# A change to a kernel

A Trainium2 kernel in raw Bass. Each change is traced through the code before it is run; then its result is given, and at the end why.

## The inputs

From the reference program:

~~~python
kernel_name = 'mk_sandwich_d2_jaxref_r8_f2eb36'
~~~

The reference program's inputs, by name, type and shape:

~~~text
L0_attn_hidden: float32 [8, 512, 128]
L0_attn_Wk: float32 [32, 128]
L0_attn_Wv: float32 [32, 128]
L0_attn_Wq: float32 [32, 128]
L0_attn_Wo: float32 [128, 32]
L0_attn_ckw: float32 [32, 4]
L0_attn_ckb: float32 [32]
L0_attn_cvw: float32 [32, 4]
L0_attn_cvb: float32 [32]
L0_attn_cqw: float32 [32, 4]
L0_attn_cqb: float32 [32]
L0_attn_mW1: float32 [32, 32]
L0_attn_mW2: float32 [32, 32]
L0_attn_aW: float32 [32, 128]
L0_attn_ab: float32 [32]
L0_attn_eW: float32 [32, 128]
L0_attn_eb: float32 [32]
L0_attn_tW: float32 [32, 128]
L0_attn_tb: float32 [32]
L0_attn_norm_g: float32 [128]
L0_attn_gW: float32 [128, 128]
L0_attn_gb: float32 [128]
L0_ffn_gate_w: float32 [8, 128]
L0_ffn_beta: float32 [8]
L0_ffn_gate_proj_w: float32 [8, 128, 256]
L0_ffn_up_proj_w: float32 [8, 128, 256]
L0_ffn_down_proj_w: float32 [8, 256, 128]
L0_ffn_shared_gate_w: float32 [1, 128, 256]
L0_ffn_shared_up_w: float32 [1, 128, 256]
L0_ffn_shared_down_w: float32 [1, 256, 128]
L1_attn_gamma: float32 [128]
L1_attn_beta: float32 [128]
L1_attn_W_in: float32 [256, 128]
L1_attn_conv_w: float32 [128, 1, 3]
L1_attn_W_x: float32 [32, 128]
L1_attn_W_dt: float32 [128, 128]
L1_attn_b_dt: float32 [128]
L1_attn_A_log: float32 [128, 16]
L1_attn_D_param: float32 [128]
L1_attn_W_out: float32 [128, 128]
L1_ffn_ln_gamma: float32 [128]
L1_ffn_ln_beta: float32 [128]
L1_ffn_router_w: float32 [8, 128]
L1_ffn_gate_up_w: float32 [8, 512, 128]
L1_ffn_down_w: float32 [8, 128, 256]
~~~

## The kernel

This version passes the check below. Parts that the changes do not touch are left out, as marked.

~~~python
from contextlib import ExitStack, contextmanager
import numpy as np
import concourse.bass as bass
from concourse import mybir
F32 = mybir.dt.float32
BF16 = mybir.dt.bfloat16
I32 = mybir.dt.int32
ALU = mybir.AluOpType
ACT = mybir.ActivationFunctionType
AX = mybir.AxisListType.X
P = 128
BATCH, SEQ, H = 8, 512, 128
# ... lines 13 to 15 left out
GROUPS, B4 = 2, 4
D = 32
CHUNK = 64
CHUNKS = SEQ // CHUNK
# ... lines 20 to 26 left out
PARTS = [
    ("proj", 6 * D), ("gate", H), ("gate_b", H), ("norm_g", H), ("wo", B4 * H),
    ("conv_w", 12), ("conv_b", 3), ("bias3", 3), ("mem", 2 * D),
# ... lines 30 to 32 left out
    ("ident", P), ("quad", P), ("neg_i", CHUNK), ("mean_bd", P), ("mean_sel", B4 * 64),
# ... lines 34 to 36 left out
AT = {}
# ... lines 38 to 42 left out
class Count:
    def __init__(self):
        self.base, self.k = 0, 0
    def one(self):
        self.k += 1
        return 1
    @property
    def now(self):
        return self.base + self.k
    @contextmanager
    def loop(self, eng, n, per):
        start = self.now
        with eng.Fori(0, n) as i:
            self.base, self.k = start + i * per, 0
# ... lines 57 to 63 stand in the diff
    with ctx:
        def sb(name, shape, dt=F32):
            return ctx.enter_context(nc.sbuf_tensor(name, shape, dt))
        def sem(name):
            return ctx.enter_context(nc.semaphore(name))
        xres = sb("xres", [P, TILES, H])
        pk = sb("pk", [P, PACKED])
        def par(name, a=0, b=None):
            at, width = AT[name]
            return pk[:, at + a:at + (width if b is None else b)]
# ... lines 74 to 78 left out
        def carve(name, shape, dt=F32):
            n = int(np.prod(shape[1:])) // (2 if dt == BF16 else 1)
            a = scratch[:, carved[0]:carved[0] + n]
            carved[0] += n
            assert carved[0] <= SCRATCH, (name, carved[0])
            if dt != F32:
                a = a.bitcast(dt)
            axes = " ".join(f"a{k}" for k in range(1, len(shape)))
            if len(shape) == 2:
                return a
            return a.rearrange(f"p ({axes}) -> p {axes}", **{f"a{k}": shape[k] for k in range(1, len(shape))})
# ... lines 90 to 99 left out
        bank = ctx.enter_context(nc.psum_tensor("bank", [P, 8, 512], F32))
        S = {}
        def sg(name):
            if name not in S:
                S[name] = sem(name)
# ... lines 105 to 110 stand in the diff
            s = st[:, lo:hi, :]
            nc.vector.tensor_tensor(lnt[:, 0, 0:n], s[:, :, 1], s[:, :, 4], ALU.add).then_inc(v_step, cv.one())
            nc.vector.tensor_tensor(lnt[:, 1, 0:n], s[:, :, 1], s[:, :, 4], ALU.subtract).then_inc(v_step, cv.one())
            nc.vector.tensor_tensor(lnt[:, 2, 0:n], s[:, :, 2], s[:, :, 5], ALU.add).then_inc(v_step, cv.one())
            v.wait_ge(v_step, cv.now)
# ... lines 116 to 119 left out
            v.wait_ge(v_step, cv.now)
            if twice:
                nc.vector.tensor_tensor(var[:, lo:hi], lnt[:, 1, 0:n], lnt[:, 2, 0:n], ALU.add).then_inc(v_step, cv.one())
                v.wait_ge(v_step, cv.now)
# ... lines 124 to 163 left out
        def prep_gpsimd(pool):
            nc.gpsimd.memset(zeros[:, :], 0.0).then_inc(sg("zeros_ready"), 1)
            nc.gpsimd.memset(pow_c[:, :], -0.5).then_inc(p_step, cp.one())
            pool.wait_ge(p_step, cp.now)
            rsqrts(0, 16)
            rsqrts(16, 32)
        def prep_vector(v):
# ... lines 171 to 176 left out
            for g in range(GROUPS):
# ... lines 178 to 180 left out
                v.wait_ge(v_step, cv.now)
                moments(v, g * 16, g * 16 + 16)
            v.wait_ge(sg("rstd_ready"), 2)
            with cv.loop(v, GROUPS, 9) as g:
                def gate_add(b4):
                    v.wait_ge(sg("gt_done"), g * B4 + b4 + 1)
                    nc.vector.tensor_tensor(
                        gate_t[:, bass.ds(g * 16 + b4 * TPB, TPB), :],
                        bank[:, GB, :].rearrange("p (j c) -> p j c", j=TPB),
                        gb_n[:, None, :].broadcast_to([P, TPB, H]), ALU.add).then_inc(sg("gt_free"), 1)
                for b4 in range(B4):
                    v.wait_ge(sg("xn_free"), g * B4 + b4 + 1)
                    for j in range(TPB):
                        t = g * 16 + b4 * TPB + j
                        i = nc.vector.tensor_scalar(xn[:, b4 % 2, j, :], xres[:, t, :], mean[:, bass.ds(t, 1)],
                                                    rstd[:, bass.ds(t, 1)], ALU.subtract, ALU.mult)
                    i.then_inc(sg("xn_ready"), 1)
                    if b4 >= 1:
                        gate_add(b4 - 1)
                gate_add(B4 - 1)
                v.wait_ge(sg("pre_ready"), g + 1)
                for tap in range(4):
                    for kind in range(3):
                        src = pre[:, kind, tap:tap + SEQ]
                        dst = kvq[:, kind, g, :]
                        w = par("conv_w", kind * 4 + tap, kind * 4 + tap + 1)
                        if tap == 0:
                            i = nc.vector.tensor_scalar(dst, src, w, par("conv_b", kind, kind + 1), ALU.mult, ALU.add)
                        else:
                            i = nc.vector.scalar_tensor_tensor(dst, src, w, dst, ALU.mult, ALU.add)
                        if tap < 3:
                            i.then_inc(v_step, cv.one())
                    if tap < 3:
                        v.wait_ge(v_step, cv.now)
# ... lines 215 to 219 left out
            starts = lambda a: a.rearrange("p (c t) -> p c t", t=CHUNK)[:, :, 0:1]
# ... lines 221 to 228 left out
            v.wait_ge(v_step, cv.now)
            nc.vector.tensor_copy(starts(tmp(2)), starts(tmp(0))).then_inc(v_step, cv.one())
            nc.vector.tensor_copy(starts(tmp(3)), starts(tmp(1))).then_inc(v_step, cv.one())
            v.wait_ge(v_step, cv.now)
            nc.vector.memset(starts(tmp(0)), 0.0).then_inc(v_step, cv.one())
            nc.vector.memset(starts(tmp(1)), 0.0).then_inc(v_step, cv.one())
            v.wait_ge(v_step, cv.now)
            nc.vector.tensor_tensor_scan(flat(e_st), tmp(0), tmp(2), 0.0, ALU.mult, ALU.add).then_inc(v_step, cv.one())
            nc.vector.tensor_tensor_scan(flat(w_st), tmp(1), tmp(3), 0.0, ALU.mult, ALU.add).then_inc(v_step, cv.one())
            v.wait_ge(v_step, cv.now)
            nc.vector.tensor_tensor_scan(flat(b_st), tmp(1), flat(e_st), 0.0, ALU.mult, ALU.add).then_inc(v_step, cv.one())
            v.wait_ge(v_step, cv.now)
# ... lines 241 to 244 left out
            v.wait_ge(v_step, cv.now)
# ... lines 246 to 249 left out
            nc.vector.scalar_tensor_tensor(
                yco.rearrange("p (c t) -> p c t", t=CHUNK),
                bank[:, 4:8, :].rearrange("p b n -> p (b n)").rearrange("p (c t) -> p c t", t=CHUNK), 0.1,
                par("neg_i")[:, None, :].broadcast_to([P, 4 * CHUNKS, CHUNK]),
                ALU.mult, ALU.mult).then_inc(v_step, cv.one())
            v.wait_ge(v_step, cv.now)
            nc.vector.tensor_tensor_scan(xco, eta_c, yco, 0.0, ALU.mult, ALU.add).then_inc(v_step, cv.one())
            v.wait_ge(v_step, cv.now)
            nc.vector.tensor_tensor_scan(yco, keep_c, xco, 0.0, ALU.mult, ALU.add).then_inc(sg("coef_ready"), 1)
        def prep_tensor(pe):
# ... lines 260 to 263 left out
            with pe.Fori(0, GROUPS) as g:
                for b4 in range(B4):
                    u = g * B4 + b4
                    pe.wait_ge(sg("xn_ready"), u + 1)
                    for j in range(TPB):
                        i = nc.tensor.transpose(bank[:, TB, j * P:(j + 1) * P], xn[:, b4 % 2, j, :], ident)
# ... lines 270 to 272 left out
                    for j in range(TPB):
                        i = nc.tensor.matmul(bank[:, GB, j * H:(j + 1) * H], xT[:, b4 % 2, j * P:(j + 1) * P],
                                             gw_n[:, :], start=True, stop=True)
                    i.then_inc(sg("gt_done"), 1)
                    if b4 == 0:
                        pe.wait_ge(sg("kinds_free"), g + 1)
                    for kind in range(6):
                        i = nc.tensor.matmul(bank[D * b4:D * b4 + D, 2 + kind, :], par("proj", kind * D, kind * D + D),
                                             xT[:, b4 % 2, :], start=True, stop=True)
# ... lines 282 to 284 left out
            for k, s in enumerate((sge, sga)):
# ... lines 286 to 288 left out
            def spread(s, at):
                for b4 in range(B4):
                    for g in range(GROUPS):
                        i = nc.tensor.matmul(bank[64 * g:64 * g + 64, at + b4, :], par("mean_sel", b4 * 64, b4 * 64 + 64),
# ... lines 293 to 300 left out
        def prep_scalar(act):
# ... lines 302 to 305 left out
            for n in range(2):
                for h in range(HALVES):
                    act.dma_start(rows_d[n][h].rearrange("(s p) c -> p s c", p=P),
                                  zeros[:, None, :].broadcast_to([P, HALF_SLOTS, H])).then_inc(sg("zeroed"), 16)
            act.wait_ge(sg("packed_in"), 16)
            act.wait_ge(sg("pre_zero"), 1)
            with act.Fori(0, GROUPS) as g:
                for b4 in range(B4):
                    u = g * B4 + b4
                    act.wait_ge(sg("xn_free"), u + 3)
                    act.wait_ge(sg("xT_free"), u + 1)
                    nc.scalar.activation(xT[:, b4 % 2, :], bank[:, TB, :], ACT.Identity).then_inc(sg("xT_ready"), 1)
                act.wait_ge(sg("xT_free"), g * B4 + B4 + 2)
                act.wait_ge(sg("pre_free"), g + 1)
                for kind in range(3):
                    i = nc.scalar.activation(pre[:, kind, 3:3 + SEQ], bank[:, 2 + kind, :], ACT.Identity)
                i.then_inc(sg("pre_ready"), 1)
                nc.scalar.activation(sga[:, g, :], bank[:, 5, :], ACT.Sigmoid, bias=par("bias3", 0, 1))
                nc.scalar.activation(sge[:, g, :], bank[:, 6, :], ACT.Sigmoid, bias=par("bias3", 1, 2))
                nc.scalar.activation(tabs[:, g, :], bank[:, 7, :], ACT.Abs, bias=par("bias3", 2, 3))
                nc.scalar.activation(tlin[:, g, :], bank[:, 7, :], ACT.Identity,
# ... lines 327 to 329 left out
            act.wait_ge(a_step, ca.now)
            nc.scalar.activation(tabs[:, :, :], tabs[:, :, :], ACT.Ln, bias=1.0).then_inc(sg("theta_parts"), 1)
        ks = carve("ks", [P, 2, GROUPS, CHUNK])
        vs = carve("vs", [P, 2, GROUPS, CHUNK])
        qx = carve("qx", [P, 2, GROUPS, B4, CHUNK])
        qa = carve("qa", [P, 2, GROUPS, CHUNK])
        qb = carve("qb", [P, 2, GROUPS, CHUNK])
        kh = carve("kh", [P, 2, P])
        vt = carve("vt", [P, P])
# ... lines 339 to 345 stand in the diff
        sig = carve("sig", [P, P])
        dsilu = carve("dsilu", [P, P])
        hT = carve("hT", [P, 2, GROUPS, CHUNK])
        eT = carve("eT", [P, GROUPS, CHUNK])
        p1 = carve("p1", [P, B4, CHUNK])
        p2 = carve("p2", [P, B4, CHUNK])
        sig2 = carve("sig2", [P, GROUPS, CHUNK])
        h2 = carve("h2", [P, GROUPS, CHUNK])
        h2x = carve("h2x", [P, GROUPS, B4, CHUNK])
        h2a = carve("h2a", [P, GROUPS, CHUNK])
        h2b = carve("h2b", [P, GROUPS, CHUNK])
        wc = carve("wc", [P, GROUPS, 2, D])
        sc = carve("sc", [P, GROUPS, 2, D])
        sd = carve("sd", [P, GROUPS, 2, D])
        wx = carve("wx", [P, 2, GROUPS * 2, B4, D])
# ... lines 361 to 370 stand in the diff
            return bass.ds(i * CHUNK, CHUNK)
        def expand(dst, src):
            return nc.vector.tensor_tensor(
                dst, src[:, :, :, :].rearrange("p g k d -> p (g k) d")[:, :, None, :].broadcast_to([P, 4, B4, D]),
                quad4[:, None, :, :].broadcast_to([P, 4, B4, D]), ALU.mult)
# ... lines 376 to 382 left out
        def recur_gpsimd(pool):
            pool.wait_ge(sg("coef_ready"), 1)
            def stage(i, p):
                nc.gpsimd.tensor_copy(ks[:, p], kvq[:, 0, :, at(i)])
                nc.gpsimd.tensor_copy(vs[:, p], kvq[:, 1, :, at(i)])
                for g in range(GROUPS):
                    nc.gpsimd.tensor_tensor(qx[:, p, g], kvq[:, 2, g, at(i)][:, None, :].broadcast_to([P, B4, CHUNK]),
                                            quad_t.broadcast_to([P, B4, CHUNK]), ALU.mult)
                nc.gpsimd.tensor_tensor(qa[:, p], kvq[:, 2, :, at(i)], w_st[:, :, at(i)], ALU.mult)
                nc.gpsimd.tensor_tensor(qb[:, p], kvq[:, 2, :, at(i)], b_st[:, :, at(i)],
                                        ALU.mult).then_inc(sg("staged"), 1)
            def step(i, p, chain, back):
                if back:
                    pool.wait_ge(sg("h2_ready"), i)
                    nc.gpsimd.tensor_tensor(h2a[:, :, :], h2[:, :, :], w_st[:, :, at(i - 1)], ALU.mult)
                    nc.gpsimd.tensor_tensor(h2b[:, :, :], h2[:, :, :], b_st[:, :, at(i - 1)],
                                            ALU.mult).then_inc(sg("h2ab"), 1)
# ... lines 400 to 411 stand in the diff
                    if back:
                        pool.wait_ge(sg("r1_done"), i)
                    stage(i + 1, 1 - p)
                step(i, p, chain, back)
# ... lines 416 to 421 stand in the diff
                    nc.scalar.activation(sig[:, :], bank[:, A_B, 0:P], ACT.Sigmoid).then_inc(sg("sig_ready"), 1)
# ... lines 423 to 449 stand in the diff
                nc.vector.tensor_copy(wc[:, g], par("mem").rearrange("p (k d) -> p k d", k=2)).then_inc(v_step, cv.one())
            nc.vector.memset(sc[:, :, :, :], 0.0).then_inc(v_step, cv.one())
            v.wait_ge(v_step, cv.now)
# ... lines 453 to 524 stand in the diff
                expand(wx[:, 1 - p], wc).then_inc(sg("wx_ready"), 1)
                for g in range(GROUPS):
                    nc.vector.scalar_tensor_tensor(sc[:, g], sc[:, g], last(e_st, g), fresh(g, 0),
                                                   ALU.mult, ALU.add).then_inc(v_step, cv.one())
                v.wait_ge(v_step, cv.now)
# ... lines 530 to 544 stand in the diff
                step(2 * r + 2, 0, True, True)
            step(CHUNKS - 1, 1, True, True)
            step(CHUNKS, 0, False, True)
# ... lines 548 to 572 stand in the diff
                    pe.wait_ge(sg("wx_ready"), i + 1)
                    for g in range(GROUPS):
                        j = nc.tensor.matmul(bank[64 * g:64 * g + 64, A_B, 0:P], ks[:, p, g, :], w(p, g, 0),
                                             start=True, stop=True)
                    j.then_inc(sg("a_done"), 1)
                    for k, src in enumerate((ks, vs)):
# ... lines 579 to 593 stand in the diff
                                             start=True, stop=True)
# ... lines 595 to 607 stand in the diff
                        j = nc.tensor.matmul(bank[64 * g:64 * g + 64, PD_B, P:2 * P], eT[:, g, :], w2x[:, p, g, :],
# ... lines 609 to 626 stand in the diff
                            for b4 in range(B4):
                                j = nc.tensor.matmul(
                                    bank[D * b4:D * b4 + D, G_B + g, 64 * k:64 * k + 64],
# ... lines 630 to 635 stand in the diff
            for n in range(GROUPS * TPB):
                g, j = divmod(n, TPB)
                if n >= 2:
                    pe.wait_ge(sg("o_read"), n - 1)
                nc.tensor.matmul(bank[:, n % 2, :], ret[:, g, j * P:(j + 1) * P], par("wo"),
                                 start=True, stop=True).then_inc(sg("o_done"), 1)
        tiles = lambda a: a[:, :].rearrange("p (t c) -> p t c", t=TILES)
# ... lines 643 to 645 left out
        def post_scalar(act):
            o5 = o_all.rearrange("p (g b j) c -> p g b j c", g=GROUPS, b=B4)
            for n in range(GROUPS * TPB):
                g, j = divmod(n, TPB)
                act.wait_ge(sg("o_done"), n + 1)
                src = bank[:, n % 2, :].rearrange("p (b c) -> p b c", b=B4)
                nc.scalar.activation(o5[:, g, :, j, :], src, ACT.Identity)
# ... lines 653 to 655 left out
        def post_vector(v):
            s4 = st[:, :, 0].rearrange("p (g b j) -> p g b j", g=GROUPS, b=B4)
            for n in range(GROUPS * TPB):
                g, j = divmod(n, TPB)
                v.wait_ge(sg("o_read"), n + 1)
                nc.vector.tensor_reduce(s4[:, g, :, j], o_sq[:, n % 2, :].rearrange("p (b c) -> p b c", b=B4),
                                        AX, ALU.add).then_inc(sg("sq_read"), 1)
# ... lines 663 to 665 left out
            v.wait_ge(sg("rstd_ready"), n_asked[0])
            def gated(b):
                for t in range(b * TPB, (b + 1) * TPB):
                    i = nc.vector.scalar_tensor_tensor(o_all[:, t, :], o_all[:, t, :], rstd[:, t:t + 1],
                                                       gate_t[:, t, :], ALU.mult, ALU.mult)
# ... lines 671 to 679 stand in the diff
            vdo(v, i)
        def flow_vector(v, src, finish, twice, follow, lag):
            branch, fresh = {}, {}
            for s in range(BATCH + 2 + lag):
# ... lines 684 to 686 left out
                if 0 <= s - 1 < BATCH:
# ... lines 688 to 690 left out
                    for t in range(b * TPB, (b + 1) * TPB):
                        i = nc.vector.tensor_scalar(src[:, t, :], src[:, t, :], mean[:, t:t + 1], rstd[:, t:t + 1],
                                                    ALU.subtract, ALU.mult)
                    vdo(v, i)
                    vdo(v, nc.vector.tensor_tensor(xres[:, four, :], xres[:, four, :], src[:, four, :], ALU.add))
# ... lines 696 to 756 left out
        def route_scalar(act, n, half):
            for b in range(BATCH):
# ... lines 759 to 761 left out
                nc.scalar.activation(turned(n, b), bank[:, T0 + b % 2, :], ACT.Identity).then_inc(sg("xb_ready"), 1)
# ... lines 763 to 765 left out
        def route_tensor(pe, n):
            pe.wait_ge(sg("o_read"), GROUPS * TPB)
            def rank(h):
                pe.wait_ge(sg("hot_ready"), n * HALVES + h + 1)
                for k, w in enumerate(("before", "ones")):
# ... lines 771 to 794 left out
        def half_of(h):
            tl = slice(h * HALF, (h + 1) * HALF)
            return tl, (lambda a: a[:, tl, :]), (lambda a: a[:, tl, None].broadcast_to([P, HALF, EXPERTS]))
        def choose(v, dst, h):
            tl, of, wide = half_of(h)
            vdo(v, nc.vector.tensor_reduce(m32[:, 0, tl], of(key), AX, ALU.max))
            vdo(v, nc.vector.tensor_tensor(of(t8), of(key), wide(m32[:, 0]), ALU.is_equal))
            vdo(v, nc.vector.tensor_tensor(of(t8), of(t8), par("rank8")[:, None, :].broadcast_to([P, HALF, EXPERTS]),
                                           ALU.mult))
            vdo(v, nc.vector.tensor_reduce(m32[:, 0, tl], of(t8), AX, ALU.max))
            vdo(v, nc.vector.tensor_tensor(of(dst), of(t8), wide(m32[:, 0]), ALU.is_equal))
        def place_vector(v, n, h):
# ... lines 807 to 811 left out
            for k in range(2):
                vdo(v, nc.vector.tensor_tensor(of(t8), of(hot[k]), of(pr), ALU.mult))
                vdo(v, nc.vector.tensor_reduce(gain[:, k, tl], of(t8), AX, ALU.add))
# ... lines 815 to 823 left out
            vdo(v, nc.vector.tensor_tensor(c8, csum[:, :, HALF - 1:HALF].broadcast_to([P, EXPERTS, HALF]),
                                           par("edge", 0, HALF)[:, None, :].broadcast_to([P, EXPERTS, HALF]), ALU.is_gt))
            vdo(v, nc.vector.tensor_reduce(e8[:, 0, :], c8, AX, ALU.add))
            vdo(v, nc.vector.tensor_tensor_scan(e8[:, 1, :], par("ones", 0, EXPERTS), e8[:, 0, :], 0.0,
                                                ALU.mult, ALU.add))
            vdo(v, nc.vector.tensor_tensor(e8[:, 2, :], e8[:, 1, :], e8[:, 0, :], ALU.subtract))
            vdo(v, nc.vector.tensor_scalar(e8[:, 3, :], e8[:, 2, :], float(P), None, ALU.mult))
            vdo(v, nc.vector.tensor_tensor(of(t8b), csum[:, :, :].rearrange("p e t -> p t e"), total, ALU.subtract))
            vdo(v, nc.vector.tensor_tensor(of(t8b), of(t8b), before, ALU.add))
            vdo(v, nc.vector.tensor_tensor(of(t8b), of(t8b), e8[:, 3, :][:, None, :].broadcast_to([P, HALF, EXPERTS]),
                                           ALU.add))
            for k in range(2):
                vdo(v, nc.vector.tensor_tensor(of(t8), of(hot[k]), of(t8b), ALU.mult))
                vdo(v, nc.vector.tensor_reduce(rowf[:, k, tl], of(t8), AX, ALU.add))
            nc.vector.tensor_copy(row_of[:, :, tl], rowf[:, :, tl]).then_inc(sg("rows_ready"), 1)
            vdo(v, nc.vector.tensor_tensor(slot8[:, :, :], par("slot")[:, :, None].broadcast_to([P, HALF_SLOTS, EXPERTS]),
                                           e8[:, 1, :][:, None, :].broadcast_to([P, HALF_SLOTS, EXPERTS]), ALU.is_ge))
            vdo(v, nc.vector.tensor_reduce(slotf[:, :], slot8[:, :, :], AX, ALU.add))
# ... lines 842 to 844 left out
        def scatter_gpsimd(pool, n, src):
            pool.wait_ge(sg("zeroed"), 16 * 2 * HALVES)
            for h in range(HALVES):
                pool.wait_ge(sg("rows_ready"), n * HALVES + h + 1)
                for t in range(h * HALF, (h + 1) * HALF):
# ... lines 850 to 852 left out
                    for k in range(2):
                        nc.gpsimd.indirect_dma_start(
                            rows_d[n][h][:, :], bass.IndirectOffsetOnAxis(ap=row_of[:, k, t:t + 1], axis=0),
                            src[k][:, t, :], None).then_inc(sg(f"sorted{h}"), 16)
        def gather_gpsimd(pool, n, dst, flow):
            def gather(h, t):
                for k in range(2):
# ... lines 860 to 862 left out
                    ).then_inc(sg(f"back{t // TPB}"), 16)
# ... lines 864 to 911 left out
        def out_shared(act, b, p):
            act.wait_ge(sg("sd_done"), b + 1)
            nc.scalar.activation(o_all[:, bass.ds(b * TPB, TPB), :],
                                 bank[:, 4 + p, :].rearrange("p (j c) -> p j c", j=TPB), ACT.Identity
# ... lines 916 to 934 left out
        def has(s, lag):
            return not isinstance(s, int) or 0 <= s - lag < SLOTS
        def need(eng, name, value, base=0):
            if not isinstance(value, int) or value > 0:
# ... lines 939 to 982 left out
        def experts_scalar(act, n):
            at0 = n * SLOTS
            dma0 = n * 16 * (SLOTS // 8)
            def slot(s, m, r):
                if has(s, 0):
                    need(act, "x_turned", s + 1, at0)
                    need(act, "gu_done", s - 1, at0)
                    nc.scalar.activation(xT2[:, m % 2, :], bank[:, XT + m % 2, 0:P], ACT.Identity).then_inc(sg("xT_in"), 1)
# ... lines 991 to 995 left out
                if has(s, 2):
# ... lines 997 to 999 left out
                    nc.scalar.activation(hTb[:, o, :], bank[:, HT + o, 0:MID], ACT.Identity).then_inc(sg("hT_in"), 1)
            tiles_on(act, slot)
        def experts_vector(v, n):
            at0 = n * SLOTS
            dma0 = n * 16 * (SLOTS // 8)
            def slot(s, m, r):
# ... lines 1006 to 1011 left out
                if has(s, 3):
# ... lines 1013 to 1015 left out
                    if m4 % 4 == 0 and not (isinstance(r, int) and r == 0):
# ... lines 1017 to 1048 left out
        def lead0(b):
            for t in range(b * TPB, (b + 1) * TPB):
                i = nc.vector.tensor_scalar(rows[:, t, :], xres[:, t, :], mean[:, t:t + 1], rstd[:, t:t + 1],
                                            ALU.subtract, ALU.mult)
            i.then_inc(sg("xa_ready"), 1)
        def place0(v, h):
            tl, of, _ = half_of(h)
            vdo(v, nc.vector.tensor_tensor(of(key), of(lg), par("beta0")[:, None, :].broadcast_to([P, HALF, EXPERTS]),
# ... lines 1057 to 1059 left out
        def moe0_vector(v):
# ... lines 1061 to 1063 left out
            def combine(b):
                v.wait_ge(sg(f"back{b}"), 16 * 2 * TPB)
# ... lines 1066 to 1073 left out
        def moe0_scalar(act):
            def half(h):
                tl, of, _ = half_of(h)
                act.wait_ge(sg("lg_out"), (h + 1) * BATCH // HALVES)
                nc.scalar.activation(of(pr), of(lg), ACT.Sigmoid).then_inc(sg("pr_ready"), 1)
# ... lines 1079 to 1121 left out
        def in_batch(s, lag):
            return not isinstance(s, int) or 0 <= s - lag < BATCH
        def ssm_start(v):
            nc.vector.memset(xxp[:, :, 0:SEQ + 2], 0.0).then_inc(sg("xxp_zero"), 1)
            nc.vector.tensor_copy(pick[0:ROWS], par("pick")[0:ROWS, :, None].broadcast_to([ROWS, 2 * STATE, P])
                                  ).then_inc(sg("pick_ready"), 1)
            v.sem_inc(sg("cv_free"), 2)
        def ssm_slot_vector(v, s, asked):
            if s == 0:
                ssm_start(v)
            if in_batch(s, 0):
                v.wait_ge(sg("rstd_ready"), asked)
                v.wait_ge(sg("f_turned"), s + 1)
                for k in range(TPB):
                    t = s * TPB + k
                    i = nc.vector.tensor_scalar(xf[:, s % 2, k, :], xres[:, t, :], mean[:, t:t + 1],
                                                rstd2[:, t:t + 1], ALU.subtract, ALU.mult)
                i.then_inc(sg("f_rows"), 1)
            if in_batch(s, 2):
                b, p = s - 2, s % 2
                v.wait_ge(sg("bc_first"), b + 1)
                nc.vector.tensor_tensor(bcr[0:ROWS, p], bank[0:ROWS, 7, :], bch[0:ROWS, p], ALU.subtract).then_inc(sg("bc_rest"), 1)
# ... lines 1144 to 1152 left out
            if in_batch(s, 2):
                b, p = s - 2, s % 2
                v.wait_ge(sg("bc_second"), b + 1)
                nc.vector.tensor_tensor(at_b(bc3, b)[64:ROWS], bcr[64:ROWS, p], bcm[64:ROWS, p], ALU.subtract).then_inc(sg("bc_third"), 1)
# ... lines 1157 to 1184 left out
        def ssm_prep_scalar(act):
# ... lines 1186 to 1190 left out
            def slot(s, p):
                if in_batch(s, 2):
# ... lines 1193 to 1196 left out
                    nc.scalar.activation(bch[0:ROWS, p], bank[0:ROWS, 7, :], ACT.Identity).then_inc(sg("bc_first"), 1)
# ... lines 1198 to 1202 left out
                if in_batch(s, 2):
# ... lines 1204 to 1209 left out
                    nc.scalar.activation(bcm[64:ROWS, p], bcr[64:ROWS, p], ACT.Identity).then_inc(sg("bc_second"), 1)
# ... lines 1211 to 1215 left out
                if in_batch(s, 0):
# ... lines 1217 to 1219 left out
                    nc.scalar.activation(xxp[:, p, 1:SEQ + 1], bank[:, 2 + p, :], ACT.Identity).then_inc(sg("xx_ready"), 1)
# ... lines 1221 to 1225 left out
            act.wait_ge(a_step, ca.now)
# ... lines 1227 to 1280 left out
        def scan_scalar(act):
            act.wait_ge(sg("dt_ready"), 2)
            def batch(b, back):
                for s in range(STATE):
# ... lines 1285 to 1290 left out
                    nc.scalar.activation(cs[:, s % 2], bank[:, CB + s % 2, :], ACT.Identity).then_inc(sg("cs_ready"), 1)
# ... lines 1292 to 1353 left out
        def place1(v, h):
# ... lines 1355 to 1358 left out
            nc.vector.tensor_tensor(of(key), of(lg), wide(m32[:, 0]), ALU.subtract).then_inc(sg("key_ready"), 1)
# ... lines 1360 to 1373 left out
        def moe1_vector(v):
# ... lines 1375 to 1382 left out
            for s in range(BATCH + 1):
                if s < BATCH:
                    four = slice(s * TPB, (s + 1) * TPB)
                    v.wait_ge(sg(f"back{s}"), 2 * 16 * 2 * TPB)
# ... lines 1387 to 1517 left out
    for name, (at, width) in AT.items():
# ... lines 1519 to 1542 left out
~~~

## The check

Each version is built for the chip and then run in the instruction-level simulator with its race detector on. The run must end, and the outputs must be finite and agree with the reference within bounds. A version can fail by a data race, a semaphore race, a deadlock, NaN or inf, wrong values, a read of memory that it has not written, or a refusal by the build. The simulator fills memory that was never written with NaN and refuses most reads of bytes that still belong to an earlier tile. The race detector takes semaphore waits and drains, with what follows from them, as order. Queue order serves between TensorE's matmuls and transposes, except in the row-tile case below; on another engine it does not order a compute instruction's write after an earlier compute instruction's read, whatever the distance. It also counts as data races, when nothing orders them, two engines on one PSUM bank and 32-partition quadrant, reads included; two matmuls from different row tiles of one tiling mode into one bank and quadrant; and two Pool instructions in which different Q7 cores both read or both write the same 16 partitions, the cores being counted from each operand's start partition. A wait on an engine's compute instruction covers its earlier compute instructions. Most reads of SBUF or PSUM bytes last written under another tensor's name are refused, padding included.

## Change 1, to the kernel above

~~~diff
--- before.py
+++ after.py
@@ -57,7 +57,7 @@
             yield i
             assert self.k == per, f"{self.k} increments in a round, {per} said"
         self.base, self.k = start + n * per, 0
-STEPS_V = 15
+STEPS_V = 19
 SCRATCH = 20500
 def build(nc, x_d, packed_d, up0_d, down0_d, up1_d, down1_d, out_d):
     ctx = ExitStack()
@@ -105,6 +105,9 @@
             return S[name]
         v_step, p_step, a_step = sg("v_step"), sg("p_step"), sg("a_step")
         cv, cp, ca = Count(), Count(), Count()
+        def vdo(v, i):
+            i.then_inc(v_step, cv.one())
+            v.wait_ge(v_step, cv.now)
         def moments(v, lo, hi, twice=False):
             n = hi - lo
             lnt = lnts[:, n_asked[0] % 2]
@@ -339,7 +342,9 @@
         de = carve("de", [P, 2, P])
         dec = carve("dec", [P, 2, 2, P])
         dexy = carve("dexy", [P, 2, 2, P])
+        cxy = carve("cxy", [P, 2, B4])
         sq = carve("sq", [P, 2, P])
+        sqe = carve("sqe", [P, P])
         skh = carve("skh", [P, 2, B4])
         sde = carve("sde", [P, 2, B4])
         cl = carve("cl", [P, 3, B4])
@@ -361,10 +366,12 @@
         sx = carve("sx", [P, 2, GROUPS * 2, B4, D])
         w2x = carve("w2x", [P, 2, GROUPS, P])
         ret = carve("ret", [P, GROUPS, SEQ])
-        A_B, KV_B, SC_B, TR_B, PD_B, G_B, W2_B = 0, 1, 2, 3, 4, 5, 7
+        A_B, KV_B, SC_B, TR_B, PD_B, G_B, R_B = 0, 1, 2, 3, 4, 5, 7
         y5 = yco.rearrange("p (b c t) -> p b c t", b=B4, c=CHUNKS)
         x5 = xco.rearrange("p (b c t) -> p b c t", b=B4, c=CHUNKS)
         quad_t = quad4[:, :, 0:1]
+        w2_bank = bank[:, KV_B, 256:512]
+        r_bank = bank[:, R_B, :].rearrange("p (g k t) -> p g k t", g=GROUPS, k=4)
         def grp(a, g):
             return a[64 * g:64 * g + 64]
         def at(i):
@@ -400,12 +407,6 @@
                 if chain:
                     pool.wait_ge(sg("norm_ready"), i + 1)
                     nc.gpsimd.tensor_tensor(cl[:, 2, :], cl[:, 1, :], pow_c[:, 0:B4], ALU.pow).then_inc(sg("clip_ready"), 1)
-                    pool.wait_ge(sg("dec_ready"), i + 1)
-                    nc.gpsimd.tensor_tensor(
-                        dexy[:, :, 0, :].rearrange("p k (b d) -> p k b d", b=B4),
-                        dec[:, p].rearrange("p k (b d) -> p k b d", b=B4),
-                        x5[:, :, i, CHUNK - 1:CHUNK][:, None, :, :].broadcast_to([P, 2, B4, D]),
-                        ALU.mult).then_inc(sg("dx_ready"), 1)
             stage(0, 0)
             def both(i, p, chain, back):
                 if chain and not (isinstance(i, int) and i == CHUNKS - 1):
@@ -416,6 +417,9 @@
             chunks_on(pool, both)
         def recur_scalar(act):
             act.wait_ge(sg("coef_ready"), 1)
+            def turned_w2(p):
+                nc.scalar.activation(w2x[:, p], w2_bank.rearrange("p (g n) -> p g n", g=2),
+                                     ACT.Identity).then_inc(sg("w2_ready"), 1)
             def step(i, p, chain, back):
                 if chain:
                     act.wait_ge(sg("a_done"), i + 1)
@@ -423,27 +427,25 @@
                     act.wait_ge(sg("kv_done"), i + 1)
                     nc.scalar.activation(kh[:, 0, :], bank[:, KV_B, 0:P], ACT.Identity)
                     nc.scalar.activation(vt[:, :], bank[:, KV_B, P:2 * P], ACT.Identity).then_inc(sg("kv_ready"), 1)
+                if back:
+                    act.wait_ge(sg("r1_done"), i)
+                    nc.scalar.activation(sig2[:, :, :], r_bank[:, :, 0, :], ACT.Sigmoid).then_inc(sg("sig2_ready"), 1)
+                if chain:
                     act.wait_ge(sg("hT_done"), i + 1)
                     nc.scalar.activation(hT[:, p], bank[:, TR_B, 0:P].rearrange("p (g t) -> p g t", g=2),
                                          ACT.Identity).then_inc(sg("hT_ready"), 1)
                 if chain and back:
                     act.wait_ge(sg("w2_done"), i + 1)
-                    nc.scalar.activation(w2x[:, p], bank[:, W2_B, 0:2 * P].rearrange("p (g n) -> p g n", g=2),
-                                         ACT.Identity).then_inc(sg("w2_ready"), 1)
-                if back:
-                    act.wait_ge(sg("r1_done"), i)
-                    nc.scalar.activation(sig2[:, :, :], bank[:, G_B:G_B + 2, 0:CHUNK], ACT.Sigmoid).then_inc(sg("sig2_ready"), 1)
+                    turned_w2(p)
                 if chain:
                     act.wait_ge(sg("eT_done"), i + 1)
                     nc.scalar.activation(eT[:, :, :], bank[:, TR_B, P:2 * P].rearrange("p (g t) -> p g t", g=2),
                                          ACT.Identity).then_inc(sg("eT_ready"), 1)
                 if back:
                     act.wait_ge(sg("r3_done"), i)
-                    nc.scalar.activation(ret[:, :, at(i - 1)], bank[:, G_B:G_B + 2, CHUNK:2 * CHUNK],
-                                         ACT.Identity).then_inc(sg("ret_ready"), 1)
+                    nc.scalar.activation(ret[:, :, at(i - 1)], r_bank[:, :, 1, :], ACT.Identity).then_inc(sg("ret_ready"), 1)
             act.wait_ge(sg("w2_done"), 1)
-            nc.scalar.activation(w2x[:, 0], bank[:, W2_B, 0:2 * P].rearrange("p (g n) -> p g n", g=2),
-                                 ACT.Identity).then_inc(sg("w2_ready"), 1)
+            turned_w2(0)
             chunks_on(act, step)
         def recur_vector(v):
             for g in range(GROUPS):
@@ -453,72 +455,72 @@
             v.wait_ge(sg("coef_ready"), 1)
             expand(sx[:, 0], sc)
             expand(wx[:, 0], wc).then_inc(sg("wx_ready"), 1)
-            def chain_a(i, p):
+            heads = lambda a: a.rearrange("p k (b d) -> p k b d", b=B4)
+            def hidden(i, p, first):
                 v.wait_ge(sg("sig_ready"), i + 1)
                 a = bank[:, A_B, 0:P]
-                v.wait_ge(sg("hT_done"), i) if not (isinstance(i, int) and i == 0) else None
+                if not first:
+                    v.wait_ge(sg("hT_done"), i)
                 nc.vector.tensor_tensor(kh[:, 1, :], a, sig[:, :], ALU.mult).then_inc(sg("h_ready"), 1)
                 v.wait_ge(sg("h_ready"), i + 1)
-                nc.vector.scalar_tensor_tensor(dsilu[:, :], a, 1.0, kh[:, 1, :], ALU.add, ALU.subtract).then_inc(v_step, cv.one())
-                v.wait_ge(v_step, cv.now)
+                vdo(v, nc.vector.scalar_tensor_tensor(dsilu[:, :], a, 1.0, kh[:, 1, :], ALU.add, ALU.subtract))
                 nc.vector.tensor_tensor(dsilu[:, :], dsilu[:, :], sig[:, :], ALU.mult).then_inc(v_step, cv.one())
                 v.wait_ge(sg("kv_ready"), i + 1)
-                nc.vector.tensor_tensor(sq[:, :, :], kh[:, :, :], kh[:, :, :], ALU.mult).then_inc(v_step, cv.one())
-                v.wait_ge(v_step, cv.now)
-                nc.vector.tensor_reduce(skh[:, :, :], sq[:, :, :].rearrange("p k (b d) -> p k b d", b=B4), AX,
-                                        ALU.add).then_inc(v_step, cv.one())
+                vdo(v, nc.vector.tensor_tensor(sq[:, :, :], kh[:, :, :], kh[:, :, :], ALU.mult))
+                nc.vector.tensor_reduce(skh[:, :, :], heads(sq[:, :, :]), AX, ALU.add).then_inc(v_step, cv.one())
                 v.wait_ge(sg("pred_done"), i + 1)
                 nc.vector.tensor_tensor(de[:, 1, :], bank[:, PD_B, 0:P], vt[:, :], ALU.subtract).then_inc(sg("e_ready"), 1)
-            def back_a(i):
+            def read_hidden(i):
                 v.wait_ge(sg("sig2_ready"), i)
-                nc.vector.tensor_tensor(h2[:, :, :], bank[:, G_B:G_B + 2, 0:CHUNK], sig2[:, :, :],
-                                        ALU.mult).then_inc(sg("h2_ready"), 1)
+                nc.vector.tensor_tensor(h2[:, :, :], r_bank[:, :, 0, :], sig2[:, :, :], ALU.mult).then_inc(sg("h2_ready"), 1)
                 v.wait_ge(sg("h2_ready"), i)
                 nc.vector.tensor_tensor(h2x[:, :, :, :], h2[:, :, None, :].broadcast_to([P, GROUPS, B4, CHUNK]),
                                         quad_t[:, None, :, :].broadcast_to([P, GROUPS, B4, CHUNK]),
                                         ALU.mult).then_inc(sg("h2x_ready"), 1)
-            def chain_b(i, p):
+            def e_norm(i):
+                v.wait_ge(sg("e_ready"), i + 1)
+                vdo(v, nc.vector.tensor_tensor(sqe[:, :], de[:, 1, :], de[:, 1, :], ALU.mult))
+                vdo(v, nc.vector.tensor_reduce(sde[:, 1, :], sqe[:, :].rearrange("p (b d) -> p b d", b=B4), AX, ALU.add))
+                vdo(v, nc.vector.tensor_tensor(sde[:, 1, :], sde[:, 1, :], skh[:, 1, :], ALU.mult))
+            def norms(i, p):
                 v.wait_ge(sg("dh_done"), i + 1)
-                nc.vector.tensor_tensor(de[:, 0, :], bank[:, PD_B, P:2 * P], dsilu[:, :], ALU.mult).then_inc(v_step, cv.one())
-                v.wait_ge(v_step, cv.now)
-                v.wait_ge(sg("e_ready"), i + 1)
-                nc.vector.tensor_tensor(sq[:, :, :], de[:, :, :], de[:, :, :], ALU.mult).then_inc(v_step, cv.one())
-                v.wait_ge(v_step, cv.now)
-                nc.vector.tensor_reduce(sde[:, :, :], sq[:, :, :].rearrange("p k (b d) -> p k b d", b=B4), AX,
-                                        ALU.add).then_inc(v_step, cv.one())
-                v.wait_ge(v_step, cv.now)
-                nc.vector.tensor_tensor(sde[:, :, :], sde[:, :, :], skh[:, :, :], ALU.mult).then_inc(v_step, cv.one())
-                v.wait_ge(v_step, cv.now)
-                nc.vector.tensor_tensor(cl[:, 0, :], sde[:, 0, :], sde[:, 1, :], ALU.add).then_inc(v_step, cv.one())
-                v.wait_ge(v_step, cv.now)
+                vdo(v, nc.vector.tensor_tensor(de[:, 0, :], bank[:, PD_B, P:2 * P], dsilu[:, :], ALU.mult))
+                vdo(v, nc.vector.tensor_tensor(sqe[:, :], de[:, 0, :], de[:, 0, :], ALU.mult))
+                vdo(v, nc.vector.tensor_reduce(sde[:, 0, :], sqe[:, :].rearrange("p (b d) -> p b d", b=B4), AX, ALU.add))
+                vdo(v, nc.vector.tensor_tensor(sde[:, 0, :], sde[:, 0, :], skh[:, 0, :], ALU.mult))
+                vdo(v, nc.vector.tensor_tensor(cl[:, 0, :], sde[:, 0, :], sde[:, 1, :], ALU.add))
                 nc.vector.tensor_scalar(cl[:, 1, :], cl[:, 0, :], 25.0, None, ALU.max).then_inc(sg("norm_ready"), 1)
-            def back_b(i):
+            def read_weights(i, chain):
                 v.wait_ge(sg("s2_done"), i)
-                nc.vector.tensor_tensor(p2[:, :, :], bank[:, SC_B, 0:256].rearrange("p (b t) -> p b t", b=B4),
+                if chain:
+                    v.wait_ge(sg("s1_done"), i + 1)
+                nc.vector.tensor_tensor(p2[:, :, :], bank[:, SC_B, 256:512].rearrange("p (b t) -> p b t", b=B4),
                                         y5[:, :, i - 1, :], ALU.mult).then_inc(sg("p2_ready"), 1)
-            def chain_c(i, p):
+            def update(i, p):
                 v.wait_ge(sg("s1_done"), i + 1)
                 nc.vector.tensor_tensor(p1[:, :, :], bank[:, SC_B, 0:256].rearrange("p (b t) -> p b t", b=B4),
                                         y5[:, :, i, :], ALU.mult).then_inc(sg("p1_ready"), 1)
                 v.wait_ge(sg("clip_ready"), i + 1)
-                nc.vector.tensor_tensor(
-                    dec[:, p].rearrange("p k (b d) -> p k b d", b=B4),
-                    de[:, :, :].rearrange("p k (b d) -> p k b d", b=B4),
-                    cl[:, 2, :][:, None, :, None].broadcast_to([P, 2, B4, D]), ALU.mult).then_inc(sg("dec_ready"), 1)
-                v.wait_ge(sg("dec_ready"), i + 1)
-                nc.vector.tensor_tensor(
-                    dexy[:, :, 1, :].rearrange("p k (b d) -> p k b d", b=B4),
-                    dec[:, p].rearrange("p k (b d) -> p k b d", b=B4),
-                    y5[:, :, i, CHUNK - 1:CHUNK][:, None, :, :].broadcast_to([P, 2, B4, D]),
-                    ALU.mult).then_inc(sg("dy_ready"), 1)
+                for w, coef in enumerate((x5, y5)):
+                    j = nc.vector.tensor_tensor(cxy[:, w, :, None], coef[:, :, i, CHUNK - 1:CHUNK], cl[:, 2, :, None],
+                                                ALU.mult)
+                vdo(v, j)
+                for k in range(2):
+                    j = nc.vector.tensor_tensor(
+                        heads(dexy[:, k]), de[:, k, :].rearrange("p (b d) -> p b d", b=B4)[:, None, :, :].broadcast_to([P, 2, B4, D]),
+                        cxy[:, :, :, None].broadcast_to([P, 2, B4, D]), ALU.mult)
+                j.then_inc(sg("dxy_ready"), 1)
+                nc.vector.tensor_tensor(heads(dec[:, p]), heads(de[:, :, :]),
+                                        cl[:, 2, :][:, None, :, None].broadcast_to([P, 2, B4, D]),
+                                        ALU.mult).then_inc(sg("dec_ready"), 1)
                 v.wait_ge(sg("g_done"), i + 1)
                 last = lambda a, g: a[:, g, bass.ds(i * CHUNK + CHUNK - 1, 1)]
                 fresh = lambda g, w: bank[:, G_B + g, 0:128].rearrange("p (k w d) -> p k w d", k=2, w=2)[:, :, w, :]
                 for g in range(GROUPS):
                     nc.vector.scalar_tensor_tensor(sd[:, g], sc[:, g], last(b_st, g), fresh(g, 1),
                                                    ALU.mult, ALU.add).then_inc(v_step, cv.one())
-                v.wait_ge(v_step, cv.now)
                 for g in range(GROUPS):
+                    v.wait_ge(v_step, cv.now - 1)
                     nc.vector.scalar_tensor_tensor(wc[:, g], wc[:, g], last(w_st, g), sd[:, g],
                                                    ALU.mult, ALU.add).then_inc(v_step, cv.one())
                 v.wait_ge(v_step, cv.now)
@@ -530,15 +532,16 @@
                 expand(sx[:, 1 - p], sc).then_inc(sg("sx_ready"), 1)
             def step(i, p, chain, back):
                 if chain:
-                    chain_a(i, p)
+                    hidden(i, p, not back)
                 if back:
-                    back_a(i)
+                    read_hidden(i)
                 if chain:
-                    chain_b(i, p)
+                    e_norm(i)
+                    norms(i, p)
                 if back:
-                    back_b(i)
+                    read_weights(i, chain)
                 if chain:
-                    chain_c(i, p)
+                    update(i, p)
             step(0, 0, True, False)
             with cv.loop(v, (CHUNKS - 2) // 2, 2 * STEPS_V) as r:
                 step(2 * r + 1, 1, True, True)
@@ -548,25 +551,26 @@
         def recur_tensor(pe):
             def flip_w2(p):
                 for g in range(GROUPS):
-                    i = nc.tensor.transpose(bank[:, W2_B, g * P:(g + 1) * P],
+                    i = nc.tensor.transpose(w2_bank[:, g * P:(g + 1) * P],
                                             wx[:, p, 2 * g + 1].rearrange("p b d -> p (b d)"), ident)
                 i.then_inc(sg("w2_done"), 1)
             def w(p, g, k):
                 return wx[:, p, 2 * g + k].rearrange("p b d -> p (b d)")
             def s(p, g, k):
                 return sx[:, p, 2 * g + k].rearrange("p b d -> p (b d)")
-            def back_sum(p, k, src, pair, a, b, col):
+            def read_out(p, k, src, a, b):
                 for g in range(GROUPS):
-                    o = bank[:, G_B + g, col:col + CHUNK]
+                    o = r_bank[:, g, k, :]
                     nc.tensor.matmul(o, w(p, g, k), a[:, g, :], start=True, stop=False)
                     nc.tensor.matmul(o, s(p, g, k), b[:, g, :], start=False, stop=True)
                     for b4 in range(B4):
-                        i = nc.tensor.matmul(bank[D * b4:D * b4 + D, G_B + g, col:col + CHUNK],
-                                             grp(dec[:, p, pair, D * b4:D * b4 + D], g), grp(src[:, b4, :], g),
+                        i = nc.tensor.matmul(r_bank[D * b4:D * b4 + D, g, k, :],
+                                             grp(dec[:, p, k, D * b4:D * b4 + D], g), grp(src[:, b4, :], g),
                                              start=False, stop=True, skip_group_check=True)
                 return i
             pe.wait_ge(sg("wx_ready"), 1)
             flip_w2(0)
+            pe.wait_ge(sg("w2_ready"), 1)
             def step(i, p, chain, back):
                 if chain:
                     pe.wait_ge(sg("staged"), i + 1)
@@ -579,15 +583,11 @@
                         j = nc.tensor.transpose(bank[:, KV_B, k * P:(k + 1) * P],
                                                 src[:, p].rearrange("p g t -> p (g t)"), ident)
                     j.then_inc(sg("kv_done"), 1)
-                    if back:
-                        flip_w2(p)
-                if back:
-                    pe.wait_ge(sg("p1_ready"), i)
-                    pe.wait_ge(sg("sx_ready"), i)
-                    back_sum(1 - p, 0, p1, 0, qa[:, 1 - p], qb[:, 1 - p], 0).then_inc(sg("r1_done"), 1)
-                if chain:
                     pe.wait_ge(sg("h_ready"), i + 1)
                     nc.tensor.transpose(bank[:, TR_B, 0:P], kh[:, 1, :], ident).then_inc(sg("hT_done"), 1)
+                    if back:
+                        pe.wait_ge(sg("kv_ready"), i + 1)
+                        flip_w2(p)
                     pe.wait_ge(sg("hT_ready"), i + 1)
                     for g in range(GROUPS):
                         j = nc.tensor.matmul(bank[64 * g:64 * g + 64, PD_B, 0:P], hT[:, p, g, :], w(p, g, 1),
@@ -595,13 +595,6 @@
                     j.then_inc(sg("pred_done"), 1)
                     pe.wait_ge(sg("e_ready"), i + 1)
                     nc.tensor.transpose(bank[:, TR_B, P:2 * P], de[:, 1, :], ident).then_inc(sg("eT_done"), 1)
-                if back:
-                    pe.wait_ge(sg("h2x_ready"), i)
-                    for g in range(GROUPS):
-                        j = nc.tensor.matmul(bank[64 * g:64 * g + 64, SC_B, 0:256], hT[:, 1 - p, g, :],
-                                             h2x[:, g].rearrange("p b t -> p (b t)"), start=True, stop=True)
-                    j.then_inc(sg("s2_done"), 1)
-                if chain:
                     pe.wait_ge(sg("eT_ready"), i + 1)
                     pe.wait_ge(sg("w2_ready"), i + 1)
                     for g in range(GROUPS):
@@ -609,18 +602,22 @@
                                              start=True, stop=True)
                     j.then_inc(sg("dh_done"), 1)
                 if back:
-                    pe.wait_ge(sg("p2_ready"), i)
-                    pe.wait_ge(sg("h2ab"), i)
-                    back_sum(1 - p, 1, p2, 1, h2a, h2b, CHUNK).then_inc(sg("r3_done"), 1)
+                    pe.wait_ge(sg("h2x_ready"), i)
+                    for g in range(GROUPS):
+                        j = nc.tensor.matmul(bank[64 * g:64 * g + 64, SC_B, 256:512], hT[:, 1 - p, g, :],
+                                             h2x[:, g].rearrange("p b t -> p (b t)"), start=True, stop=True)
+                    j.then_inc(sg("s2_done"), 1)
                 if chain:
                     for g in range(GROUPS):
                         j = nc.tensor.matmul(bank[64 * g:64 * g + 64, SC_B, 0:256], ks[:, p, g, :],
                                              qx[:, p, g].rearrange("p b t -> p (b t)"), start=True, stop=True)
                     j.then_inc(sg("s1_done"), 1)
-                    pe.wait_ge(sg("dx_ready"), i + 1)
-                    pe.wait_ge(sg("dy_ready"), i + 1)
-                    if back:
-                        pe.wait_ge(sg("ret_ready"), i)
+                if back:
+                    pe.wait_ge(sg("p2_ready"), i)
+                    pe.wait_ge(sg("h2ab"), i)
+                    read_out(1 - p, 1, p2, h2a, h2b).then_inc(sg("r3_done"), 1)
+                if chain:
+                    pe.wait_ge(sg("dxy_ready"), i + 1)
                     pe.sem_inc(sg("g_started"), 1)
                     for g in range(GROUPS):
                         for k in range(2):
@@ -630,6 +627,12 @@
                                     grp(kh[:, k, D * b4:D * b4 + D], g), grp(dexy[:, k, :, D * b4:D * b4 + D], g),
                                     start=True, stop=True)
                     j.then_inc(sg("g_done"), 1)
+                    pe.wait_ge(sg("p1_ready"), i + 1)
+                    pe.wait_ge(sg("dec_ready"), i + 1)
+                    if back:
+                        pe.wait_ge(sg("sx_ready"), i)
+                        pe.wait_ge(sg("ret_ready"), i)
+                    read_out(p, 0, p1, qa[:, p], qb[:, p]).then_inc(sg("r1_done"), 1)
             chunks_on(pe, step)
         def post_tensor(pe):
             pe.wait_ge(sg("ret_ready"), CHUNKS)
@@ -671,9 +674,6 @@
                 vdo(v, i)
                 stats(v, o_all, b)
             flow_vector(v, o_all, gated, False, lambda s, asked: route_slot_vector(v, 0, lead0, place0, s, asked), ROUTE_LAG)
-        def vdo(v, i):
-            i.then_inc(v_step, cv.one())
-            v.wait_ge(v_step, cv.now)
         def stats(v, src, b):
             for t in range(b * TPB, (b + 1) * TPB):
                 i = nc.vector.bn_stats(st[:, t, :], src[:, t, :])
~~~

### Trace

1. The diff, in its order.
   - `STEPS_V` goes 15 to 19. `vdo` moves up beside `cv` and its later definition goes.
   - `cxy` [P,2,4] and `sqe` [P,128] are carved.
   - `W2_B` goes. Turned weights move to bank 1 columns 256:512 (`w2_bank`). Read-outs move from banks 5 and 6 to bank 7 (`r_bank`, g x 4 x 64).
   - Pool loses its `dexy` product and the waits on `dec_ready`.
   - ScalarE: `sig2` moves before `hT`, `turned_w2` follows `hT`, and reads come from `r_bank`.
   - VectorE: the e norm is split off, `cxy` and all of `dexy` are made here, and `s2` is read from bank 2 columns 256:512.
   - TensorE: `flip_w2` moves after `hT`, `s2` after `dh`, and the first read-out to the end of its own chunk.

2. Count of `v_step` in a round. `hidden`: dsilu, dsilu, sq, skh = 4. `e_norm`: 3. `norms`: 5. `update`: one `vdo(v, j)`, then sd 2, wc 2, sc 2 = 7. The total is 19, and the loop's `2 * STEPS_V` is 38 for two steps. With sd ending at N, `cv.now - 1` is N-1 for g=0 (sd[0]) and N for g=1 (sd[1], since wc[0] made `now` N+1). Only VectorE raises this semaphore. The count agrees.

3. Deadlock, chunk 0. TensorE flips, ScalarE waits `w2_done` 1, copies, and raises `w2_ready` to 1; TensorE goes on. A and kv follow, then `sig_ready`, `h_ready`, `hT_done`, `hT_ready`, `pred_done`, `e_ready`, `eT_done`, `eT_ready`, dh (`w2_ready` 1 is met), `s1_done`. VectorE reaches `norm_ready`, Pool gives `clip_ready`, VectorE gives `dxy_ready` and `dec_ready`, TensorE gives `g_done` and `r1_done` 1. VectorE then expands `wx`.

4. Middle trip, i=3. ScalarE's `r1_done` 3 was raised at the end of TensorE's chunk 2, so `sig2` needs nothing later. TensorE waits `kv_ready` 4, flips (`w2_done` 4), and ScalarE takes `hT` and then the turn. VectorE makes `h2x` after `e_ready` and before waiting `dh_done`; TensorE reaches s2 after dh, so neither waits backwards. `p2` needs `s2_done` 3 and `s1_done` 4, both issued before TensorE waits `p2_ready` 3. `ret_ready` 3 follows `r3_done` 3, while TensorE is in G. `sx_ready` 3 came from chunk 2. Pool's `r1_done` 3 is the same increment as ScalarE's. No cycle.

5. Last trip, i=8 without chain. ScalarE waits `r1_done` 8, VectorE `sig2_ready` 8, TensorE `h2x_ready` 8, then s2, p2 and r3 with parity 1, then `ret_ready` 8, which `post_tensor` waits for. This closes.

6. Bank 1. Can the turn meet a kv read or write? `pe.wait_ge(sg("kv_ready"), i + 1)` stands before the flip, and `w2_ready` i+1 is waited before dh, hence before the next chunk's kv transposes. At the start `pe.wait_ge(sg("w2_ready"), 1)` does the same. Closed.

7. Bank 2. s1 is written while VectorE might read s2. `if chain: v.wait_ge(sg("s1_done"), i + 1)` holds `p2` until both writes are over. The next s2 write comes after `p1_ready` i+1 and `p2_ready` i, both waited by TensorE. In chunk 8 there is no s1. Closed.

8. Bank 7 between engines. ScalarE's sig2 read is ordered before VectorE's h2 by `sig2_ready`, and h2 before TensorE's k=1 writes by `h2x_ready` and `p2_ready`. ScalarE reads k=1 after `r3_done`, and the k=0 writes wait `ret_ready`. Earlier spread data in the bank was consumed by VectorE before `coef_ready`, which Pool waits before raising `staged`. Closed.

9. Bank 7, written-bits. Both g now share one bank, so does g=1's `start=True` destroy g=0? The Trainium skill's PSUM page says a first matmul clears bits over the bank and written quadrants, not data. For each g the order is w (start), s, four b4 sums; g=0 is finished before g=1 starts. The same holds for k=1 before the next k=0. The sums are right.

10. Bank 7, row tiles. The b4 products use `grp(dec..., g)`: K=64 at rows 0 for g=0 and 64 for g=1, into the same quadrants of bank 7. Earlier they had banks 5 and 6. Is this the forbidden pair? Between the last g=0 product and the first g=1 product stand `nc.tensor.matmul(o, w(p, g, k), ...)` and the s matmul. These use K=128, M=128: another tiling mode covering all rows. Queue order serves from the small tile to the full matmul and from it to the next small tile, so the pair is ordered through them. Directly adjacent products of one g stay in one row tile. G products keep separate banks 5 and 6. This rests on order passing through the full matmul; it is the thinnest close here.

11. Banks 3, 4, 5 and 6. eT is written after `hT_ready`; the next hT after `eT_ready`. dh follows `e_ready`. G waits `dxy_ready` i+1, which lies after VectorE's previous `fresh` reads. Closed.

12. Staged buffers. `stage(i+1, 1-p)` overwrites chunk i-1's parity after `r1_done` i. That count is now chunk i-1's own read-out, TensorE's last use of those qa, qb, ks and qx. Closed.

13. Weights and `dec`. `read_out(p, 0, ...)` at i uses wx[p], sx[p], dec[p]: `sx_ready` i and `dec_ready` i+1 are waited. VectorE rewrites wx[1-p] in the same update, but only after `g_done` i+1, which follows r3's reads of 1-p. wx[p] is rewritten one chunk later after `g_done` i+2, which covers r1. dec[p] is rewritten two chunks later, after r3 of the chunk between. Closed.

14. Small tiles. `sqe`: every write and reduce goes through `vdo`. `skh` is read in `e_norm` after the sqe `vdo`, whose count includes it. `cxy` is finished by `vdo(v, j)` before dexy; its next write follows `g_done`, which follows `dxy_ready`. `cl[:, 2]` is rewritten by Pool after the next `norm_ready`, past VectorE's reads. `de` is rewritten after waits on sd's later counts, which cover the dexy and dec reads. `p1` is rewritten after `s1_done` i+1, past the previous read-out; `h2a` after `h2_ready`, past `g_done`. Closed.

15. Shapes and values. dexy[:, k] seen by `heads` is [P,2(w),4,32]; `de` broadcasts over w, `cxy` over d. It equals the old dec times x or y. G still reads `dexy[:, k, :, ...]` with w order x, y. Operands have three free dims and are in SBUF; PSUM reads are one per VectorE instruction.

16. Space. `cxy` and `sqe` add 136 words. The recurrence's printed carves come to 10276 words; what the omitted lines carve before them is not shown, so the total against 20500 cannot be formed. The growth is 544 bytes.

17. Weighing. No certain fault follows. The riskiest new access is the g=1 row-tile sum into bank 7 after the g=0 sum; the full-array `nc.tensor.matmul(o, w(p, g, k), a[:, g, :], start=True, stop=False)` between closes it. A data race there is the leading alternative, a scratch overflow the next. The forecast is a pass.

Verdict before the run: it passes the check (chance of passing: 71 in 100).

### Result

The version failed with a data race.

~~~text
PsumBankConflict: PSUM bank conflict (core 0): PE WRITE(bank) and the earlier PE WRITE(bank) both use PSUM bank 7, partitions 0-31, and nothing orders them: the earlier instruction is PE instruction #173 and engine PE is only synchronized with PE instructions through #154. PSUM collision: two Tensor Engine matmuls from different row tiles (stationary operands at SBUF partitions 0 and 64, tiling mode 64x32) write the same PSUM bank quadrant (partitions 0-31 and 0-31) without ordering. The PE array runs different row tiles of one tiling mode concurrently; on trn2 this is NRT error 1004 (PSUM_COLLISION) at 4 or more fp32 columns per matmul and silently wrong sums at 1-2 columns.
Prior Instruction I-5209 :  PE Matmult out=[dt.float32@bank_set+3584:[[4096, 32], [1, 64]]] in=[dt.float32@scratch_set+14768:[[20500, 64], [1, 64]], dt.float32@scratch_set+12684:[[20500, 64], [1, 32]]] start_tensor_calc=False stop_tensor_calc=True tile_size=(64, 32) tile_position=(0, 0) 
Current Instruction I-5215 :  PE Matmult out=[dt.float32@bank_set+3840:[[4096, 32], [1, 64]]] in=[dt.float32@scratch_set+1326768:[[20500, 64], [1, 64]], dt.float32@scratch_set+1324684:[[20500, 64], [1, 32]]] start_tensor_calc=False stop_tensor_calc=True tile_size=(64, 32) tile_position=(64, 0) 
~~~

## Trying a fix

Step 10 names this pair, rows 0 and 64 in bank 7, but closes it wrongly: for the race detector, full matmuls between I-5209 and I-5215 do not order row tiles; PE is synchronized only through #154, before #173. Completion of group 0 must be waited for, in both `read_out` calls; this keeps the new banks.

~~~diff
--- before.py
+++ after.py
@@ -559,5 +559,5 @@
             def s(p, g, k):
                 return sx[:, p, 2 * g + k].rearrange("p b d -> p (b d)")
-            def read_out(p, k, src, a, b):
+            def read_out(p, k, src, a, b, halves):
                 for g in range(GROUPS):
                     o = r_bank[:, g, k, :]
@@ -568,4 +568,7 @@
                                              grp(dec[:, p, k, D * b4:D * b4 + D], g), grp(src[:, b4, :], g),
                                              start=False, stop=True, skip_group_check=True)
+                    if g == 0:
+                        i.then_inc(sg("half_read"), 1)
+                        pe.wait_ge(sg("half_read"), halves)
                 return i
             pe.wait_ge(sg("wx_ready"), 1)
@@ -616,5 +619,5 @@
                     pe.wait_ge(sg("p2_ready"), i)
                     pe.wait_ge(sg("h2ab"), i)
-                    read_out(1 - p, 1, p2, h2a, h2b).then_inc(sg("r3_done"), 1)
+                    read_out(1 - p, 1, p2, h2a, h2b, i * 2).then_inc(sg("r3_done"), 1)
                 if chain:
                     pe.wait_ge(sg("dxy_ready"), i + 1)
@@ -633,5 +636,5 @@
                         pe.wait_ge(sg("sx_ready"), i)
                         pe.wait_ge(sg("ret_ready"), i)
-                    read_out(p, 0, p1, qa[:, p], qb[:, p]).then_inc(sg("r1_done"), 1)
+                    read_out(p, 0, p1, qa[:, p], qb[:, p], i * 2 + 1).then_inc(sg("r1_done"), 1)
             chunks_on(pe, step)
         def post_tensor(pe):
~~~

The wait covers all four group 0 products before group 1 begins. Counts run 1 in chunk 0, then 2i and 2i+1, ending at 16. From r3 to r1 `ret_ready` orders the tiles; from r1 to the next r3 `sig2_ready`, `h2_ready` and `h2x_ready` do. Only TensorE raises `half_read`, and each later increment follows the wait. The new semaphore is balanced by `dx_ready` and `dy_ready` becoming `dxy_ready`. The remaining risk is a later fault that the first one hid. Chance of passing: 86 in 100.

The patched version passed the check.

The pass confirms that waiting for group 0 clears the reported race in both `read_out` calls and that `half_read` never deadlocks; the patched version was not run on a chip. It cures the fault and keeps one bank 7. It also holds back group 1's `w` and `s` matmuls, which are not row tiles of that mode. The wait could stand after those two, just before group 1's b4 products, or each group could have its own bank, as before the change.

## Why change 1 failed

The deciding rule is the checker's: queue order serves between TensorE's matmuls and transposes except between two matmuls from different row tiles of one tiling mode into one bank and quadrant. The Trainium skill's PSUM page also leaves synchronizing row tiles to software. Before the change `G_B + g` gave each group its own bank.

Chip harm is unclear (not run): adjacent row tiles collide with error 1004, but whether the intervening full-array matmuls keep these apart is open.

The trace in hindsight. Step 10 found the pair, then closed it on an assumption: "Queue order serves from the small tile to the full matmul and from it to the next small tile, so the pair is ordered through them." The check's exception, "except in the row-tile case below", withdraws queue order from this pair, and between the g=0 and g=1 products in `read_out` the failing version has no `wait_ge`; the patched version adds one and passes. The removed line `bank[D * b4:D * b4 + D, G_B + g, col:col + CHUNK]` showed the earlier protection, and step 10 even noted the separate banks. Step 17 repeated the false close, though it rightly named a race there as the leading alternative. Step 9's accumulation argument holds but does not bear on concurrent row tiles. Step 2's count of 19 holds.

To carry over. When a change brings results from different row tiles of one tiling mode into one PSUM bank and quadrant, such as K=64 matmuls with operands at partitions 0 and 64, look for semaphore waits or a drain that order them, directly or through another engine, or for a separate bank or quadrant for each. Full-array matmuls issued in between did not count as order for this checker.
